# Moving the expert products one stage earlier and the output transpose into the next sequence's first stage, with PSUM slots renumbered to match

A Trainium2 kernel in raw Bass, reviewed for correctness before it was run.

## The reference

~~~python
import numpy as np
import jax
import jax.numpy as jnp
def _softmax(x, axis=-1):
    return jax.nn.softmax(x, axis=axis)
def _gelu(x):
    return jax.nn.gelu(x, approximate=True)
def _silu(x):
    return jax.nn.silu(x)
def _sigmoid(x):
    return jax.nn.sigmoid(x)
def _layernorm(x, axis=-1, eps=1e-05):
    m = jnp.mean(x, axis=axis, keepdims=True)
    v = jnp.var(x, axis=axis, keepdims=True)
    return (x - m) / jnp.sqrt(v + eps)
def _scatter_add(tgt, idx, src, axis=0):
    return tgt.at[idx].add(src)
def _segment_sum(src, seg, n):
    return jax.ops.segment_sum(src, seg, n)
kernel_name = 'mk_prb_d1_jaxref_r8_33e034'
def setup_inputs(seed: int=0):
    np.random.seed(seed)
    _w = jnp.asarray
    def _L0_attn_setup():
        import jax, jax.numpy as jnp
        import numpy as np
        B, N, DIM = (2, 256, 128)
        HEADS, DHEAD = (16, 64)
        GNN_DEPTH = 2
        EPS = 1e-05
        def layer_norm(x, gamma):
            mu = jnp.mean(x, axis=-1, keepdims=True)
            var = jnp.var(x, axis=-1, keepdims=True)
            return (x - mu) / jnp.sqrt(var + EPS) * gamma
        key = jax.random.key(seed)
        ks = jax.random.split(key, 12)
        hd = HEADS * DHEAD
        s = lambda fan: 1.0 / np.sqrt(fan)
        return {'x': jax.random.normal(ks[0], (B, N, DIM), dtype=jnp.float32), 'gamma_in': jnp.ones((DIM,), dtype=jnp.float32), 'Wq': jax.random.normal(ks[1], (DIM, hd), dtype=jnp.float32) * s(DIM), 'Wk': jax.random.normal(ks[2], (DIM, hd), dtype=jnp.float32) * s(DIM), 'Wv': jax.random.normal(ks[3], (DIM, hd), dtype=jnp.float32) * s(DIM), 'gnn_w': jax.random.normal(ks[4], (GNN_DEPTH, DHEAD, DHEAD), dtype=jnp.float32) * s(DHEAD), 'gnn_b': jnp.zeros((GNN_DEPTH, DHEAD), dtype=jnp.float32), 'lin_w': jax.random.normal(ks[5], (DHEAD, DHEAD), dtype=jnp.float32) * s(DHEAD), 'lin_b': jnp.zeros((DHEAD,), dtype=jnp.float32), 'Wo': jax.random.normal(ks[6], (hd, DIM), dtype=jnp.float32) * s(hd), 'gamma_out': jnp.ones((DIM,), dtype=jnp.float32)}
    _L0_attn_in = _L0_attn_setup()
    def _L0_ffn_setup():
        import jax, jax.numpy as jnp
        import numpy as np
        D_MODEL, FF_DIM = (128, 256)
        N_SHARED, N_ROUTED, TOP_K = (1, 8, 2)
        BATCH, SEQ = (2, 256)
        key = jax.random.key(seed)
        ks = jax.random.split(key, 8)
        init = lambda k, shape: jax.random.normal(k, shape, jnp.float32) * 0.02
        x = jax.random.normal(ks[0], (BATCH, SEQ, D_MODEL), jnp.float32)
        Wg = init(ks[1], (D_MODEL, N_ROUTED))
        Ws1 = init(ks[2], (D_MODEL, FF_DIM))
        Ws3 = init(ks[3], (D_MODEL, FF_DIM))
        Ws2 = init(ks[4], (FF_DIM, D_MODEL))
        We1 = init(ks[5], (N_ROUTED, D_MODEL, FF_DIM))
        We3 = init(ks[6], (N_ROUTED, D_MODEL, FF_DIM))
        We2 = init(ks[7], (N_ROUTED, FF_DIM, D_MODEL))
        return {'x': x, 'Wg': Wg, 'Ws1': Ws1, 'Ws3': Ws3, 'Ws2': Ws2, 'We1': We1, 'We3': We3, 'We2': We2}
    _L0_ffn_in = _L0_ffn_setup()
    _d = {'L0_attn_x': _L0_attn_in['x'], 'L0_attn_gamma_in': _L0_attn_in['gamma_in'], 'L0_attn_Wq': _L0_attn_in['Wq'], 'L0_attn_Wk': _L0_attn_in['Wk'], 'L0_attn_Wv': _L0_attn_in['Wv'], 'L0_attn_gnn_w': _L0_attn_in['gnn_w'], 'L0_attn_gnn_b': _L0_attn_in['gnn_b'], 'L0_attn_lin_w': _L0_attn_in['lin_w'], 'L0_attn_lin_b': _L0_attn_in['lin_b'], 'L0_attn_Wo': _L0_attn_in['Wo'], 'L0_attn_gamma_out': _L0_attn_in['gamma_out'], 'L0_ffn_Wg': _L0_ffn_in['Wg'], 'L0_ffn_Ws1': _L0_ffn_in['Ws1'], 'L0_ffn_Ws3': _L0_ffn_in['Ws3'], 'L0_ffn_Ws2': _L0_ffn_in['Ws2'], 'L0_ffn_We1': _L0_ffn_in['We1'], 'L0_ffn_We3': _L0_ffn_in['We3'], 'L0_ffn_We2': _L0_ffn_in['We2']}
    _x0 = _d['L0_attn_x']
    _d['L0_attn_x'] = jax.random.normal(jax.random.fold_in(jax.random.key(seed), 1), (8, 256, 128), dtype=_x0.dtype)
    del _x0
    return _d
def reference(L0_attn_x, L0_attn_gamma_in, L0_attn_Wq, L0_attn_Wk, L0_attn_Wv, L0_attn_gnn_w, L0_attn_gnn_b, L0_attn_lin_w, L0_attn_lin_b, L0_attn_Wo, L0_attn_gamma_out, L0_ffn_Wg, L0_ffn_Ws1, L0_ffn_Ws3, L0_ffn_Ws2, L0_ffn_We1, L0_ffn_We3, L0_ffn_We2):
    def _L0_attn_ref(x, gamma_in, Wq, Wk, Wv, gnn_w, gnn_b, lin_w, lin_b, Wo, gamma_out):
        import jax, jax.numpy as jnp
        import numpy as np
        B, N, DIM = (2, 256, 128)
        HEADS, DHEAD = (16, 64)
        GNN_DEPTH = 2
        EPS = 1e-05
        def layer_norm(x, gamma):
            mu = jnp.mean(x, axis=-1, keepdims=True)
            var = jnp.var(x, axis=-1, keepdims=True)
            return (x - mu) / jnp.sqrt(var + EPS) * gamma
        b, n, _ = x.shape
        scale = DHEAD ** (-0.5)
        xn = layer_norm(x, gamma_in)
        q = (xn @ Wq).reshape(b, n, HEADS, DHEAD).transpose(0, 2, 1, 3) * scale
        k = (xn @ Wk).reshape(b, n, HEADS, DHEAD).transpose(0, 2, 1, 3)
        v = (xn @ Wv).reshape(b, n, HEADS, DHEAD).transpose(0, 2, 1, 3)
        sim = jnp.einsum('bhid,bhjd->bhij', q, k)
        mask_value = -jnp.finfo(sim.dtype).max
        causal_mask = jnp.triu(jnp.ones((n, n), dtype=bool), k=1)
        sim = jnp.where(causal_mask, mask_value, sim)
        attn = jax.nn.softmax(sim.astype(jnp.float32), axis=-1)
        out = jnp.einsum('bhij,bhjd->bhid', attn, v)
        adj = attn.reshape(b * HEADS, n, n)
        adj = jnp.clip(adj + jnp.eye(n, dtype=adj.dtype), 0.0, 1.0)
        deg = jnp.sum(adj, axis=-1, keepdims=True)
        feats = v.reshape(b * HEADS, n, DHEAD)
        for l in range(GNN_DEPTH):
            h = feats @ gnn_w[l] + gnn_b[l]
            h = jnp.einsum('bij,bjd->bid', adj, h) / deg
            feats = jax.nn.gelu(h + feats, approximate=False)
        gnn_out = feats @ lin_w + lin_b
        out = out + gnn_out.reshape(b, HEADS, n, DHEAD)
        out = out.transpose(0, 2, 1, 3).reshape(b, n, HEADS * DHEAD)
        return layer_norm(out @ Wo, gamma_out)
    def _L0_ffn_ref(x, Wg, Ws1, Ws3, Ws2, We1, We3, We2):
        import jax, jax.numpy as jnp
        import numpy as np
        D_MODEL, FF_DIM = (128, 256)
        N_SHARED, N_ROUTED, TOP_K = (1, 8, 2)
        BATCH, SEQ = (2, 256)
        B, S, d = x.shape
        E = Wg.shape[1]
        xf = x.reshape(-1, d)
        T = xf.shape[0]
        gates = jax.nn.sigmoid(xf @ Wg)
        vals, idx = jax.lax.top_k(gates, TOP_K)
        vals = vals / vals.sum(axis=-1, keepdims=True)
        w = jnp.zeros((T, E), x.dtype).at[jnp.arange(T)[:, None], idx].add(vals)
        shared = jax.nn.silu(xf @ Ws1) * (xf @ Ws3) @ Ws2
        h = jax.nn.silu(jnp.einsum('td,edf->tef', xf, We1)) * jnp.einsum('td,edf->tef', xf, We3)
        routed = jnp.einsum('tef,efd,te->td', h, We2, w)
        out = (shared + routed) / (N_SHARED + TOP_K)
        return out.reshape(B, S, d)
    x = L0_attn_x
    xn = _layernorm(x, axis=-1)
    x = x + _L0_attn_ref(xn, L0_attn_gamma_in, L0_attn_Wq, L0_attn_Wk, L0_attn_Wv, L0_attn_gnn_w, L0_attn_gnn_b, L0_attn_lin_w, L0_attn_lin_b, L0_attn_Wo, L0_attn_gamma_out) + _L0_ffn_ref(xn, L0_ffn_Wg, L0_ffn_Ws1, L0_ffn_Ws3, L0_ffn_Ws2, L0_ffn_We1, L0_ffn_We3, L0_ffn_We2)
    return x
_drawn_inputs = setup_inputs
def setup_inputs(seed=0):
    import zlib
    import numpy as np
    out = dict(_drawn_inputs(seed))
    spreads = {'L0_attn_gamma_in': (1.0, 0.2),
     'L0_attn_gnn_b': (0.0, 0.1),
     'L0_attn_lin_b': (0.0, 0.1),
     'L0_attn_gamma_out': (1.0, 0.2)}
    factors = {'L0_ffn_Wg': 8.0,
     'L0_ffn_Ws1': 8.0,
     'L0_ffn_Ws3': 8.0,
     'L0_ffn_Ws2': 8.0,
     'L0_ffn_We1': 8.0,
     'L0_ffn_We3': 8.0,
     'L0_ffn_We2': 8.0}
    for name, (base, spread) in spreads.items():
        noise = np.random.default_rng([zlib.crc32(name.encode()), seed]).standard_normal(out[name].shape)
        drawn = base * np.exp(spread * noise) if base else spread * noise
        out[name] = jnp.asarray(drawn.astype(out[name].dtype))
    for name, factor in factors.items():
        out[name] = (out[name] * factor).astype(out[name].dtype)
    return out
~~~

## The kernel before

This version passed the check below.

Parts that the change does not touch are left out, as marked.

~~~python
from contextlib import ExitStack
import concourse.bass as bass
from concourse import mybir
from concourse.alu_op_type import AluOpType as ALU
F32 = mybir.dt.float32
F32R = mybir.dt.float32r
U32 = mybir.dt.uint32
ACT = mybir.ActivationFunctionType
AX_X = mybir.AxisListType.X
P = 128
T = 2
H, DH = 16, 64
PAIRS = H // 2
E = 9
C = 2
VHW = 2 * DH + 2
BANKS = 8
STACKS = 2
EPS = 1e-5
MASKED = -3.0e38
def product_jobs():
    jobs = []
    up = lambda e: [("gate_up", e), ("up", e)]
    two = lambda kind, n: [(kind, 2 * n), (kind, 2 * n + 1)]
    for s in range(PAIRS):
        if s >= 1:
            jobs += two("turn", s - 1)
        if s + 1 < PAIRS:
            jobs += two("scores", s + 1)
        jobs.append(("vh", s))
        if s + 2 < PAIRS:
            jobs.append(("qm", s + 2))
        if s >= 2:
            jobs += up(s - 2)
        if s >= 1:
            jobs += two("layer1", s - 1)
        if s >= 3:
            jobs.append(("down", s - 3))
    jobs += two("turn", PAIRS - 1) + up(6) + two("layer1", PAIRS - 1) + [("down", 5)]
    jobs += two("layer2", 0) + up(7) + two("weigh2", 0) + [("down", 6)]
    jobs += two("layer2", 1) + up(8) + [("x_turn", 0), ("down", 7)] + two("weigh2", 1)
    stack = lambda p: ("stack", p)
    part = lambda p: ("out", p)
    jobs += [("gates", 1), ("qm", PAIRS), stack(0), ("qm", PAIRS + 1), stack(1), ("down", 8), stack(2), part(0), part(1)]
    jobs += [stack(3), part(2), stack(4), part(3), stack(5), part(4), stack(6), part(5), stack(7)]
    jobs += [("scores", H), part(6), ("scores", H + 1), part(7), ("out_turn", 0)]
    return jobs
ORDER = product_jobs()
JOBS = [job for job in ORDER if job[0] != "out" or job[1] == 0]
SLOTS = -(-len(JOBS) // BANKS) * BANKS
READ_BY = {
    "gates": "gates_taken", "qm": "qm_split", "vh": "vh_copied", "scores": "scores_masked",
    "turn": "et_copied", "layer1": "layer1_copied", "gate_up": "silu_made", "up": "hidden_made",
    "down": "down_added", "layer2": "z_copied", "weigh2": "weigh2_scaled", "stack": "stack_split",
    "x_turn": "xt_split", "out": "y_copied", "out_turn": "y_normed",
}
AHEAD = {"gates": 1, "gates_taken": 1, "qm": 2, "qm_copied": 2, "qm_split": 2, "scores": 2, "out_turn": 1}
VECTOR_LINKS = 30
PER_SEQ = {
    "gates": 1, "qm": PAIRS, "vh": PAIRS, "scores": H, "turn": H, "layer1": H, "gate_up": E, "up": E,
    "down": E, "layer2": 4, "weigh2": 4, "stack": PAIRS, "x_turn": 1, "out": PAIRS, "out_turn": 1,
    "vh_copied": PAIRS,
    "gates_taken": 1, "ez_done": 1, "qm_copied": PAIRS, "exp_done": 2 * H, "et_copied": H, "layer1_copied": H,
    "tanh_done": E, "gelu1_done": 2, "z_copied": 4, "gelu2_done": 2, "stack_copied": PAIRS,
    "xt_copied": 1, "y_copied": 1,
    "scores_masked": H, "negmax_done": PAIRS, "diag_set": PAIRS, "silu_made": E,
    "hidden_made": E, "down_added": E, "norms_done": 2, "layer1_sum": 2,
    "weigh2_scaled": 4, "y_normed": 1, "var_eps": 3, "xa_done": 1, "chain": VECTOR_LINKS, "qm_split": PAIRS,
    "stack_split": PAIRS, "xt_split": 1, "x_taken": 1,
    "v_biased": 2, "values_out": 2, "f1_biased": 2, "layer2_sum": 2, "rstd_done": 3, "result_done": 1,
    "pool_chain": 3,
    "result_left": 1,
}
def build(nc, x, gamma_in, Wq, Wk, Wv, gnn_w, gnn_b, lin_w, lin_b, Wo, gamma_out,
          Wg, Ws1, Ws3, Ws2, We1, We3, We2, out):
    B = x.shape[0]
    DM = x.shape[2]
    F = C * P
    FE = E * F
    assert x.shape[1] == T * P and DM == P
    with ExitStack() as ctx:
        def sb(name, shape, dt=F32):
            return ctx.enter_context(nc.sbuf_tensor(name, shape, dt))
        def halves(name, shape):
            return sb(name + "_hi", shape, F32R), sb(name + "_lo", shape, F32R)
        def plain(ap):
            return ap.bitcast(F32)
        sem = {n: ctx.enter_context(nc.semaphore(n)) for n in PER_SEQ}
        once = {n: ctx.enter_context(nc.semaphore(n)) for n in (
            "ld_x0", "x_loaded", "ld_q", "ld_v", "ld_gamma", "ld_g", "ld_o", "ld_e", "ld_raw", "pool_setup", "setup_product",
            "act_setup", "dve_setup", "rounded", "o_w_rounded", "vh_w_split", "wg_split", "ffn_w_split", "o_w_split", "wo_summed",
            "counters_set", "stored", "first_var_eps", "first_rstd", "first_xa", "dve_chain")}
        def need(eng, b, name, count):
            assert 0 <= count <= PER_SEQ[name] + AHEAD.get(name, 0), (name, count)
            if b is None:
                eng.wait_ge(sem[name], count - PER_SEQ[name] + 1)
            else:
                eng.wait_ge(sem[name], b * PER_SEQ[name] + count + 1)
        psum = ctx.enter_context(nc.psum_tensor("psum", [P, BANKS, 512], F32))
        slot = {job: n for n, job in enumerate(JOBS)}
        def bank(kind, i):
            if (kind, i) not in slot:
                i += PER_SEQ[kind]
            return psum[:, slot[kind, i] % BANKS, :]
        ident = sb("ident", [P, P])
        mask1 = sb("mask1", [P, 2 * P])
        mask0 = mask1[:, P:2 * P]
# ... lines 108 to 139 left out
        D = sb("D", [P, H, T])
# ... lines 141 to 184 left out
        LOADS = dict(ld_x0=1, ld_q=2, ld_v=5, ld_gamma=1, ld_g=3, ld_o=3, ld_e=3, ld_raw=5)
# ... lines 186 to 224 left out
        SETUP = (["w_turn"] * 6 + ["x_turn"] + ["m"] * 4 + ["vw1"] * 2 + ["lin_turn"] + ["lin_wo"] * 4 + ["bias"])
# ... lines 226 to 230 left out
        def emptied(eng, n):
            eng.wait_ge(once["act_setup"], sum(map(by_act, range(n + 1))))
            if any(map(by_dve, range(n + 1))):
                eng.wait_ge(once["dve_setup"], sum(map(by_dve, range(n + 1))))
        def setup_targets(n):
            src = psum[:, n % BANKS, :]
# ... lines 237 to 260 left out
        ROUNDED = {
            "vh_w": ([w[:, :, 0:DH] for w in vh_w], wv.rearrange("p (h d) -> p h d", h=H), "ld_v"),
            "wg": ([w[:] for w in wg], wg_raw, "ld_raw"),
            "gate0": ([w[:, 0, :] for w in w_gate], s_raw[:, 0, :], "ld_raw"),
            "up0": ([w[:, 0, :] for w in w_up], s_raw[:, 1, :], "ld_raw"),
            "gate": ([w[:, 1:E, :] for w in w_gate], g_raw, "ld_raw"),
            "up": ([w[:, 1:E, :] for w in w_up], u_raw, "ld_raw"),
            "o_w": ([w[0:DH] for w in o_w], wo_raw, "ld_o"),
        }
        def upper_half(act, *names):
            for name in names:
                (hi, _), raw, load = ROUNDED[name]
                loaded(act, load)
                nc.scalar.copy(hi, raw).then_inc(once["rounded"], 1)
        def lower_half(engine, eng, name):
            (hi, lo), raw, _ = ROUNDED[name]
            if name != "o_w":
                eng.wait_ge(once["rounded"], list(ROUNDED).index(name) + 1)
            return engine.tensor_tensor(lo, raw, plain(hi), ALU.subtract)
        @block.gpsimd
        def _(pool):
            pool.memset(w1_2, 0.0).then_inc(once["pool_setup"], 1)
# ... lines 283 to 290 left out
            pool.wait_ge(once["pool_setup"], 3)
            pool.affine_select(out=ident[:], in_=ones, compare_op=ALU.is_equal, fill=0.0, base=0,
                               pattern=[[-1, P]], channel_multiplier=1)
            pool.affine_select(out=mask1[:, P:2 * P], in_=mask1[:, P:2 * P], compare_op=ALU.is_ge,
# ... lines 295 to 297 left out
                pool.wait_ge(once["first_var_eps"], n + 1)
                pool.tensor_tensor(rstd[:], var_eps[:], minus_half[:], ALU.pow).then_inc(once["first_rstd"], 1)
            loaded(pool, "ld_o")
            left = H // 2
            while left:
                rest = wo_raw if left == H // 2 else wo_part
                pool.tensor_tensor(wo_part[:, 0:left, :], rest[:, 0:left, :], rest[:, left:2 * left, :],
                                   ALU.add).then_inc(once["wo_summed"], 1)
                if left == H // 4:
                    lower_half(nc.gpsimd, pool, "vh_w").then_inc(once["vh_w_split"], 1)
                left //= 2
                if left:
                    pool.wait_ge(once["wo_summed"], {4: 1, 2: 2, 1: 3}[left])
            lower_half(nc.gpsimd, pool, "wg").then_inc(once["wg_split"], 1)
            lower_half(nc.gpsimd, pool, "gate0")
            lower_half(nc.gpsimd, pool, "up0")
            pool.wait_ge(once["o_w_rounded"], 1)
            lower_half(nc.gpsimd, pool, "o_w").then_inc(once["o_w_split"], 1)
            lower_half(nc.gpsimd, pool, "up").then_inc(once["ffn_w_split"], 1)
            loaded(pool, "ld_g")
            def rstd_of(b, n):
                need(pool, b, "var_eps", n + 1)
                pool.tensor_tensor(rstd[:], var_eps[:], minus_half[:], ALU.pow).then_inc(sem["rstd_done"], 1)
            pool.wait_ge(once["counters_set"], 1)
            def finish(b):
                rstd_of(b, 0)
                need(pool, b, "down_added", 0)
                need(pool, b, "y_normed", 1)
                pool.tensor_tensor(yn, yn, gamma_out_row[:].unsqueeze(1).to_broadcast([P, T, P]),
                                   ALU.mult).then_inc(sem["pool_chain"], 1)
                need(pool, b, "pool_chain", 1)
                pool.tensor_tensor(yn, yn, ffn[:], ALU.add).then_inc(sem["result_done"], 1)
            with pool.Fori(0, B) as b:
# ... lines 331 to 352 left out
                for hf in range(2):
                    hs = slice(hf * PAIRS, (hf + 1) * PAIRS)
                    need(pool, b, "layer2", 2 * hf + 2)
                    pool.tensor_tensor(f1[:, :, hs, :], f1[:, :, hs, :],
                                       b2_row[:].unsqueeze(1).unsqueeze(1).to_broadcast([P, T, PAIRS, DH]),
# ... lines 358 to 366 left out
        def _(act):
            act.dma_start(gamma_col[:], gamma_in.rearrange("(p o) -> p o", o=1)).then_inc(once["ld_gamma"], 16)
            act.dma_start(wk, Wk).then_inc(once["ld_q"], 16)
            for n in range(len(SETUP)):
                if n == first["x_turn"]:
                    loaded(act, "ld_gamma")
                if n == first["m"]:
                    upper_half(act, "vh_w")
                if n == first["lin_turn"]:
                    upper_half(act, "wg", "gate0", "up0")
                if by_act(n):
                    act.wait_ge(once["setup_product"], n + 1)
                    if SETUP[n] == "x_turn":
                        ins = turned_by_act(psum[:, n % BANKS, :])
                    else:
                        for whole, _, src, scale in setup_targets(n):
                            ins = nc.scalar.activation(whole, src, ACT.Copy, scale=scale)
                    ins.then_inc(once["act_setup"], 1)
            upper_half(act, "gate")
            def read(b, kind, n):
                need(act, b, kind, n + 1)
                return bank(kind, 0 if kind == "out" else n)
            def copy_qm(b, p):
# ... lines 390 to 393 left out
                nc.scalar.copy(qm0[:, p % 2], src[:, :, 0:P])
                nc.scalar.copy(qm1[0][:, p % 2], src[:, :, P:2 * P]).then_inc(sem["qm_copied"], 1)
            def take_gates(src):
                nc.scalar.copy(z_exp[:], src[:, 0:T * 8].rearrange("p (t e) -> p t e", t=T)
                               ).then_inc(sem["gates_taken"], 1)
            def exp_gates(b):
                need(act, b, "gates_taken", 1)
# ... lines 401 to 408 left out
            def copy_et(b, h):
                src = read(b, "turn", h)
                nc.scalar.copy(et[:, h, :], src[:, 0:3 * P]).then_inc(sem["et_copied"], 1)
            def copy_vh(b, n):
# ... lines 413 to 416 left out
            def copy_l1(b, h):
                src = read(b, "layer1", h)
                if h == 0:
                    act.wait_ge(once["o_w_split"], 1)
                nc.scalar.copy(l1[:, h, :, :], src[:, 0:T * VHW].rearrange("p (t d) -> p t d", t=T)
                               ).then_inc(sem["layer1_copied"], 1)
            def tanh(b, e):
                src = read(b, "gate_up", e)
                need(act, b, "down", max(e - 1, 0))
                nc.scalar.activation(hid[:, e % 2, :], src, ACT.Tanh, scale=0.5).then_inc(sem["tanh_done"], 1)
            def gelu1(b, hf):
# ... lines 428 to 435 left out
            def copy_z(b, g):
                src = read(b, "layer2", g)
                nc.scalar.copy(zt[:, 2 * g:2 * g + 2, :].rearrange("p q n -> p (q n)"), src
                               ).then_inc(sem["z_copied"], 1)
            def copy_stack(b, p):
                src = read(b, "stack", p)
                if p >= STACKS:
                    need(act, b, "out", p - STACKS + 1)
                nc.scalar.copy(of_t[0][:, p % STACKS, :], src).then_inc(sem["stack_copied"], 1)
            act.wait_ge(once["counters_set"], 1)
            need(act, None, "gates", 2)
            take_gates(bank("gates", 1))
            copy_qm(None, PAIRS)
            copy_qm(None, PAIRS + 1)
            upper_half(act, "up")
            with act.Fori(0, B) as b:
                need(act, b, "norms_done", 0)
                need(act, b, "values_out", 0)
                exps(b, 0)
                exps(b, 1)
                exp_gates(b)
                for s in range(PAIRS):
                    if s >= 1:
                        copy_et(b, 2 * s - 2)
                        copy_et(b, 2 * s - 1)
                    copy_vh(b, s)
                    if s + 2 < PAIRS:
                        copy_qm(b, s + 2)
                    if s + 1 < PAIRS:
                        exps(b, 2 * s + 2)
                    if s >= 2:
                        tanh(b, s - 2)
                    if s + 1 < PAIRS:
                        exps(b, 2 * s + 3)
                    if s >= 1:
                        copy_l1(b, 2 * s - 2)
                        copy_l1(b, 2 * s - 1)
                copy_et(b, H - 2)
                copy_et(b, H - 1)
                tanh(b, 6)
                gelu1(b, 0)
                copy_l1(b, H - 2)
                copy_l1(b, H - 1)
                copy_z(b, 0)
                copy_z(b, 1)
                tanh(b, 7)
                gelu1(b, 1)
                copy_z(b, 2)
                copy_z(b, 3)
                tanh(b, 8)
                turned_by_act(read(b, "x_turn", 0)).then_inc(sem["xt_copied"], 1)
                gelu2(b, 0)
                take_gates(read(b, "gates", 1))
                copy_qm(b, PAIRS)
                copy_stack(b, 0)
                copy_qm(b, PAIRS + 1)
                copy_stack(b, 1)
                gelu2(b, 1)
                for p in range(2, 8):
                    copy_stack(b, p)
                src = read(b, "out", PAIRS - 1)
                nc.scalar.activation(y_t, src[:, 0:T * P], ACT.Identity, bias=out_bias[:, 0:1]
                                     ).then_inc(sem["y_copied"], 1)
        @block.vector
        def _(dve):
            V = nc.vector
# ... lines 502 to 531 left out
            for n in range(len(SETUP)):
                if n == first["x_turn"]:
                    loaded(dve, "ld_gamma")
                if by_dve(n):
                    dve.wait_ge(once["setup_product"], n + 1)
                    if by_act(n):
                        emptied_by_act = sum(map(by_act, range(n + 1)))
                        dve.wait_ge(once["act_setup"], emptied_by_act)
                    if SETUP[n] == "x_turn":
                        ins = turned_by_dve(psum[:, n % BANKS, :])
                    else:
                        for hi, lo, src, scale in setup_targets(n):
                            if lo is None:
                                ins = V.tensor_copy(hi, src)
                            else:
                                ins = V.scalar_tensor_tensor(out=lo, in0=src, scalar=scale, in1=plain(hi),
                                                             op0=ALU.mult, op1=ALU.subtract)
                    ins.then_inc(once["dve_setup"], 1)
            V.tensor_copy(ROUNDED["o_w"][0][0], wo_raw).then_inc(once["o_w_rounded"], 1)
            lower_half(V, dve, "gate").then_inc(once["ffn_w_split"], 1)
            def read(b, kind, n):
                need(dve, b, kind, n + 1)
                return bank(kind, n)
            def mask_scores(b, p):
                for h in (2 * p, 2 * p + 1):
# ... lines 557 to 561 left out
                    V.tensor_tensor_reduce(ex[:, h % 4, 1:3, :].rearrange("p k j -> p (k j)"), src[:, P:3 * P], mask1[:], 1.0, MASKED,
                                           ALU.add, ALU.max, mx[:, h, 1:2]).then_inc(sem["scores_masked"], 1)
                need(dve, b, "scores_masked", 2 * p + 2)
                V.tensor_scalar(negmax[:, 2 * p:2 * p + 2, :], mx[:, 2 * p:2 * p + 2, :], -1.0, None,
                                ALU.mult).then_inc(sem["negmax_done"], 1)
            def split_qm(b, p):
                need(dve, b, "qm_copied", p + 1)
                src = bank("qm", p).rearrange("p (a n) -> p a n", a=2)
                V.tensor_tensor(qm1[1][:, p % 2], src[:, :, P:2 * P], plain(qm1[0][:, p % 2]),
                                ALU.subtract).then_inc(sem["qm_split"], 1)
            def split_stack(b, p):
                need(dve, b, "stack_copied", p + 1)
# ... lines 574 to 589 left out
            def scale_layer1(b, hf, link):
# ... lines 591 to 594 left out
                V.tensor_tensor(h1[:, :, hs, :], weighed, h1[:, :, hs, :], ALU.add).then_inc(sem["layer1_sum"], 1)
            def choose(b, part, link):
                need(dve, b, "ez_done", 1)
                g, m, s1, o1, g2, s2, o2 = (gw[:, i] for i in range(7))
# ... lines 599 to 615 left out
                else:
                    V.tensor_tensor(den, v1, v2, ALU.add)
                    link(V.tensor_tensor(m, o1, o2, ALU.add))
                    V.reciprocal(rden, den)
                    link(V.tensor_tensor(s2, m, gates[:], ALU.mult))
                    link(V.tensor_tensor(s1, s2, bc(rden, 8), ALU.mult))
                    link(V.tensor_scalar(w_exp[:], s1, 0.5 / 3.0, None, ALU.mult))
            def hidden(b, e):
                g = bank("gate_up", e)
                need(dve, b, "tanh_done", e + 1)
                V.scalar_tensor_tensor(out=hid[:, e % 2, :], in0=hid[:, e % 2, :], scalar=1.0, in1=g,
                                       op0=ALU.add, op1=ALU.mult).then_inc(sem["silu_made"], 1)
                u = read(b, "up", e)
                need(dve, b, "silu_made", e + 1)
                V.tensor_tensor(hid[:, e % 2, :], hid[:, e % 2, :], u, ALU.mult).then_inc(sem["hidden_made"], 1)
            def add_down(b, e):
                src = read(b, "down", e)
                if e == 0:
                    need(dve, b, "result_done", 1)
# ... lines 635 to 646 left out
            def scale_weigh2(b, n):
                q, t = n // 2, n % 2
                hs = slice(q * PAIRS, (q + 1) * PAIRS)
                src = read(b, "weigh2", n)
                V.tensor_tensor(h2[:, t, hs, :], src.rearrange("p (h d) -> p h d", h=PAIRS),
                                bc(rG[:, hs, t], DH), ALU.mult).then_inc(sem["weigh2_scaled"], 1)
# ... lines 653 to 656 left out
            def linker(b):
# ... lines 658 to 661 left out
                return link
            y = bank("out_turn", 0)
            def finish_stats(b, link):
                need(dve, b, "out_turn", 1)
                mean_var(2, lambda t: y[:, t * P:(t + 1) * P], link).then_inc(sem["var_eps"], 1)
            def finish_norm(b):
                need(dve, b, "result_left", 0)
                need(dve, b, "rstd_done", 1)
                normed(lambda t: yn[:, t, :], lambda t: y[:, t * P:(t + 1) * P]).then_inc(sem["y_normed"], 1)
            with dve.Fori(0, B) as b:
                link = linker(b)
                mask_scores(b, 0)
                finish_stats(b, link)
                for s in range(PAIRS):
                    if s == 1:
                        finish_norm(b)
                    if s >= 1:
                        set_diagonal(b, s)
                    if s >= 4:
                        add_down(b, s - 4)
                    if 1 <= s <= 3:
                        choose(b, s - 1, link)
                    if s == 5:
                        dve.wait_ge(once["x_loaded"], b * 16 + 16)
                        mean_var(0, lambda t: x_in[:, t, :], link).then_inc(sem["var_eps"], 1)
                    if s == 6:
                        need(dve, b, "rstd_done", 2)
                        link(normed(lambda t: xn[:, t, :], lambda t: x_in[:, t, :]))
                        mean_var(1, lambda t: xn[:, t, :], link).then_inc(sem["var_eps"], 1)
                    if s + 1 < PAIRS:
                        mask_scores(b, s + 1)
                    if s == 0:
                        set_diagonal(b, s)
                    if s == 6:
                        norms(b, 0, link)
                    if s + 2 < PAIRS:
                        split_qm(b, s + 2)
                    if s >= 2:
                        hidden(b, s - 2)
                    if s == 7:
                        need(dve, b, "rstd_done", 3)
                        normed(lambda t: xa[:, t, :], lambda t: xn[:, t, :]).then_inc(sem["xa_done"], 1)
                        scale_layer1(b, 0, link)
                add_down(b, 4)
                hidden(b, 6)
                norms(b, 1, link)
                scale_layer1(b, 1, link)
                add_down(b, 5)
                hidden(b, 7)
                scale_weigh2(b, 0)
                scale_weigh2(b, 1)
                add_down(b, 6)
                hidden(b, 8)
                add_down(b, 7)
                need(dve, b, "xt_copied", 1)
                turned_by_dve(bank("x_turn", 0)).then_inc(sem["xt_split"], 1)
                scale_weigh2(b, 2)
                scale_weigh2(b, 3)
                split_qm(b, PAIRS)
                split_stack(b, 0)
                split_qm(b, PAIRS + 1)
                split_stack(b, 1)
                add_down(b, 8)
                for p in range(2, 8):
                    split_stack(b, p)
                assert count[0] == VECTOR_LINKS, count[0]
                count[0] = 0
            finish_stats(B, linker(B))
            finish_norm(B)
        @block.tensor
        def _(pe):
# ... lines 733 to 737 left out
            for n, kind in enumerate(SETUP):
                k = n - first[kind]
                dst = setup_bank(n)
                if kind == "x_turn":
                    pe.wait_ge(once["first_xa"], 1)
                    for j, src in enumerate((xa, xn)):
                        for t in range(T):
                            ins = pe.transpose(dst[:, (2 * j + t) * P:(2 * j + t + 1) * P], src[:, t, :], ident[:])
                elif kind == "w_turn":
                    if k == 0:
                        loaded(pe, "ld_q")
# ... lines 749 to 751 left out
                    for j in range(4):
                        p = 4 * (k % 2) + j
                        ins = pe.transpose(dst[:, j * P:(j + 1) * P], w[:, p * P:(p + 1) * P], ident[:])
                elif kind == "m":
                    if k == 0:
                        emptied(pe, first["w_turn"] + 3)
                    for j in range(4):
                        h = 8 * (k // 2) + 2 * j + k % 2
                        rows = slice(DH * (h % 2), DH * (h % 2) + DH)
                        ins = pe.matmul(dst[:, j * P:(j + 1) * P], wt[rows, 0, h // 2, :], wt[rows, 1, h // 2, :],
                                        start=True, stop=True)
                elif kind == "vw1":
                    if k == 0:
                        emptied(pe, first["w_turn"] + 5)
                    for j in range(4):
                        ins = pe.matmul(dst[:, j * P:(j + 1) * P], wt[:, 2, 4 * k + j, :], w1_2,
                                        start=True, stop=True)
                elif kind == "lin_turn":
                    loaded(pe, "ld_o")
                    ins = pe.transpose(dst[0:DH, 0:DH], lin_sb, ident[0:DH, 0:DH])
                elif kind == "lin_wo":
                    if k == 0:
                        emptied(pe, first["lin_turn"])
# ... lines 775 to 777 left out
                else:
                    pe.wait_ge(once["wo_summed"], 4)
                    ins = pe.matmul(dst[:, 0:1], wo_part[:, 0, :], lin_b_col[:], start=True, stop=True)
                ins.then_inc(once["setup_product"], 1)
            emptied(pe, len(SETUP) - 1)
            pe.wait_ge(once["wg_split"], 1)
            def split_product(out, a, b, a_at, b_at, start=True, stop=True):
                pe.matmul(out, a_at(a[1]), b_at(b[0]), start=start, stop=False)
                pe.matmul(out, a_at(a[0]), b_at(b[1]), start=False, stop=False)
                return pe.matmul(out, a_at(a[0]), b_at(b[0]), start=False, stop=stop)
            whole = lambda w: w[:]
            def free_bank(b, n):
                m = n - BANKS
                while m < 0 and m + SLOTS >= len(JOBS):
                    m -= BANKS
                kind, i = JOBS[m if m >= 0 else m + SLOTS]
                if kind == "out_turn":
                    need(pe, b, READ_BY[kind], 1)
                elif m >= 0:
                    need(pe, b, READ_BY[kind], i + 1)
                else:
                    need(pe, b, READ_BY[kind], max(i + 1 - PER_SEQ[READ_BY[kind]], 0))
            def product(b, kind, i):
                dst = bank(kind, 0 if kind == "out" else i)
                if kind == "gates":
                    if b is not None:
                        need(pe, b, "xt_split", 1)
                    for t in range(T):
                        ins = split_product(dst[:, t * 8:t * 8 + 8], xn_t, wg, lambda x: x[:, t * P:(t + 1) * P], whole)
                elif kind == "qm":
                    for j in range(2):
                        ins = split_product(dst[:, j * T * P:(j + 1) * T * P], m_w, xa_t,
                                            lambda w: w[:, 2 * (i % PAIRS) + j, :], whole)
                elif kind == "scores":
                    need(pe, b, "qm_split", i // 2 + 1)
                    at = lambda q: q[:, (i // 2) % 2, i % 2, :]
                    pe.matmul(dst[:, 0:P], at(qm0), xa_t0[:], start=True, stop=True)
                    ins = split_product(dst[:, P:3 * P], qm1, xa_t, at, whole)
                elif kind == "vh":
                    q, t = i // 2, i % 2
                    if i == 0:
                        pe.wait_ge(once["vh_w_split"], 1)
                    ins = split_product(dst, xa_t, vh_w, lambda x: x[:, t * P:(t + 1) * P],
                                        lambda w: w[:, 4 * q:4 * q + 4, :].rearrange("p h d -> p (h d)"))
                elif kind == "turn":
                    need(pe, b, "diag_set", i // 2 + 1)
                    for k in range(3):
                        ins = pe.transpose(dst[:, k * P:(k + 1) * P], ex[:, i % 4, k, :], ident[:])
                elif kind == "layer1":
                    need(pe, b, "et_copied", i + 1)
                    need(pe, b, "vh_copied", 2 * (i // 4) + 2)
                    pe.matmul(dst[:, 0:VHW], et[:, i, 0:P], vh[:, 0, i, :], start=True, stop=True)
                    pe.matmul(dst[:, VHW:2 * VHW], et[:, i, P:2 * P], vh[:, 0, i, :], start=True, stop=False)
                    ins = pe.matmul(dst[:, VHW:2 * VHW], et[:, i, 2 * P:3 * P], vh[:, 1, i, :],
                                    start=False, stop=True)
                elif kind in ("gate_up", "up"):
                    w = w_gate if kind == "gate_up" else w_up
                    if i == 0:
                        pe.wait_ge(once["ffn_w_split"], 2)
                    for c in range(C):
                        ins = split_product(dst[:, c * T * P:(c + 1) * T * P], w, xn_t,
                                            lambda w: w[:, i, c * P:(c + 1) * P], whole)
                elif kind == "down":
                    if i == 0:
                        loaded(pe, "ld_e")
                    need(pe, b, "hidden_made", i + 1)
                    for t in range(T):
                        for c in range(C):
                            ins = pe.matmul(dst[:, t * P:(t + 1) * P], hid[:, i % 2, (c * T + t) * P:(c * T + t + 1) * P],
                                            w_down[:, i, c, :], start=c == 0, stop=c == C - 1)
                elif kind == "layer2":
                    need(pe, b, "gelu1_done", i // 2 + 1)
                    for j in range(2):
                        for r in range(2):
# ... lines 852 to 856 left out
                            ins = pe.matmul(dst[rows, at + P:at + 2 * P], f1[:, 1, h, :], et[:, h, 2 * P:3 * P],
                                            start=False, stop=True)
                elif kind == "weigh2":
                    q, t = i // 2, i % 2
                    need(pe, b, "z_copied", 2 * q + 2)
                    for j in range(4):
                        ins = pe.matmul(dst[:, j * P:(j + 1) * P], zt[:, 4 * q + j, t * P:(t + 1) * P], w2_2[:],
                                        start=True, stop=True)
                elif kind == "stack":
                    need(pe, b, "gelu2_done", i // 4 + 1)
                    need(pe, b, "values_out", i // 4 + 1)
                    for j in range(2):
                        for t in range(T):
                            ins = pe.transpose(dst[:, (2 * j + t) * P:(2 * j + t + 1) * P],
                                               of[:, 2 * i + j, t, 0:2 * DH], ident[:])
                elif kind == "x_turn":
                    need(pe, b, "xa_done", 1)
                    for j, src in enumerate((xa, xn)):
                        for t in range(T):
                            ins = pe.transpose(dst[:, (2 * j + t) * P:(2 * j + t + 1) * P], src[:, t, :], ident[:])
                elif kind == "out":
                    if i == 0:
                        pe.wait_ge(once["o_w_split"], 1)
                    need(pe, b, "stack_split", i + 1)
                    for j in range(2):
                        ins = split_product(dst[:, 0:T * P], o_w, of_t, lambda w: w[:, 2 * i + j, :],
                                            lambda x: x[:, i % STACKS, j * T * P:(j + 1) * T * P],
                                            start=(i, j) == (0, 0), stop=(i, j) == (PAIRS - 1, 1))
                elif kind == "out_turn":
                    need(pe, b, "y_copied", 1)
                    for t in range(T):
                        ins = pe.transpose(dst[:, t * P:(t + 1) * P], y_t[:, t * P:(t + 1) * P], ident[:])
                return ins
            pe.wait_ge(once["counters_set"], 1)
            for kind, i in (("gates", 1), ("qm", PAIRS), ("qm", PAIRS + 1), ("scores", H), ("scores", H + 1)):
                product(None, kind, i).then_inc(sem[kind], 1)
            for t in range(T):
                ins = pe.transpose(bank("out_turn", 0)[:, t * P:(t + 1) * P], ident[:], ident[:])
            ins.then_inc(sem["out_turn"], 1)
            with pe.Fori(0, B) as b:
                for kind, i in ORDER:
                    if (kind, i) in slot:
                        free_bank(b, slot[kind, i])
                    product(b, kind, i).then_inc(sem[kind], 1)
_INS = ["x", "gamma_in", "Wq", "Wk", "Wv", "gnn_w", "gnn_b", "lin_w", "lin_b", "Wo", "gamma_out"]
_FFN = ["Wg", "Ws1", "Ws3", "Ws2", "We1", "We3", "We2"]
def kernel(**inputs):
    import numpy as np
    import concourse.bacc as bacc
    from concourse.bass_utils import run_bass_kernel_spmd
    nc = bacc.Bacc("TRN2", target_bir_lowering=False, num_devices=1)
    arrays, args = {}, []
    for name in ["L0_attn_" + n for n in _INS] + ["L0_ffn_" + n for n in _FFN]:
        a = np.ascontiguousarray(inputs[name])
        arrays[f"in_{name}"] = a
        args.append(nc.dram_tensor(f"in_{name}", a.shape, mybir.dt.from_np(a.dtype), kind="ExternalInput").ap())
    out = nc.dram_tensor("out", inputs["L0_attn_x"].shape, F32, kind="ExternalOutput").ap()
    build(nc, *args, out)
    r = run_bass_kernel_spmd(nc, [arrays], core_ids=[0])
    return r.results[0]["out"]
~~~

## The change

The change starts the shared expert's gate and up products at stage 0 and runs every later expert product one stage earlier, which shortens the tail of each sequence. The transpose of the previous sequence's output moves from the end of a sequence to stage 0 of the next one, with one last transpose after the loop, so the identity transposes that primed it go away. A new semaphore `shared_split` lets expert 0 begin before the routed weights are split. The first scores of the next sequence are woven between the output projection's parts.

~~~diff
--- before.py
+++ after.py
@@ -26,25 +26,27 @@
         if s >= 1:
             jobs += two("turn", s - 1)
         if s + 1 < PAIRS:
             jobs += two("scores", s + 1)
+        if s == 0:
+            jobs.append(("out_turn", 0))
         jobs.append(("vh", s))
         if s + 2 < PAIRS:
             jobs.append(("qm", s + 2))
-        if s >= 2:
-            jobs += up(s - 2)
+        if s != 1:
+            jobs += up(max(s - 1, 0))
         if s >= 1:
             jobs += two("layer1", s - 1)
-        if s >= 3:
-            jobs.append(("down", s - 3))
-    jobs += two("turn", PAIRS - 1) + up(6) + two("layer1", PAIRS - 1) + [("down", 5)]
-    jobs += two("layer2", 0) + up(7) + two("weigh2", 0) + [("down", 6)]
-    jobs += two("layer2", 1) + up(8) + [("x_turn", 0), ("down", 7)] + two("weigh2", 1)
+        if s >= 2:
+            jobs.append(("down", s - 2))
+    jobs += two("turn", PAIRS - 1) + up(7) + two("layer1", PAIRS - 1) + [("down", 6)]
+    jobs += two("layer2", 0) + up(8) + two("weigh2", 0) + [("down", 7)]
+    jobs += two("layer2", 1) + [("x_turn", 0), ("down", 8)] + two("weigh2", 1)
     stack = lambda p: ("stack", p)
     part = lambda p: ("out", p)
-    jobs += [("gates", 1), ("qm", PAIRS), stack(0), ("qm", PAIRS + 1), stack(1), ("down", 8), stack(2), part(0), part(1)]
-    jobs += [stack(3), part(2), stack(4), part(3), stack(5), part(4), stack(6), part(5), stack(7)]
-    jobs += [("scores", H), part(6), ("scores", H + 1), part(7), ("out_turn", 0)]
+    jobs += [("gates", 1), ("qm", PAIRS), stack(0), ("qm", PAIRS + 1), stack(1), stack(2), part(0), stack(3), part(1)]
+    jobs += [part(2), stack(4), part(3), stack(5), part(4), stack(6), ("scores", H), part(5), stack(7), part(6)]
+    jobs += [("scores", H + 1), part(7)]
     return jobs
 ORDER = product_jobs()
 JOBS = [job for job in ORDER if job[0] != "out" or job[1] == 0]
 SLOTS = -(-len(JOBS) // BANKS) * BANKS
@@ -53,9 +55,9 @@
     "turn": "et_copied", "layer1": "layer1_copied", "gate_up": "silu_made", "up": "hidden_made",
     "down": "down_added", "layer2": "z_copied", "weigh2": "weigh2_scaled", "stack": "stack_split",
     "x_turn": "xt_split", "out": "y_copied", "out_turn": "y_normed",
 }
-AHEAD = {"gates": 1, "gates_taken": 1, "qm": 2, "qm_copied": 2, "qm_split": 2, "scores": 2, "out_turn": 1}
+AHEAD = {"gates": 1, "gates_taken": 1, "qm": 2, "qm_copied": 2, "qm_split": 2, "scores": 2}
 VECTOR_LINKS = 30
 PER_SEQ = {
     "gates": 1, "qm": PAIRS, "vh": PAIRS, "scores": H, "turn": H, "layer1": H, "gate_up": E, "up": E,
     "down": E, "layer2": 4, "weigh2": 4, "stack": PAIRS, "x_turn": 1, "out": PAIRS, "out_turn": 1,
@@ -87,9 +89,9 @@
             return ap.bitcast(F32)
         sem = {n: ctx.enter_context(nc.semaphore(n)) for n in PER_SEQ}
         once = {n: ctx.enter_context(nc.semaphore(n)) for n in (
             "ld_x0", "x_loaded", "ld_q", "ld_v", "ld_gamma", "ld_g", "ld_o", "ld_e", "ld_raw", "pool_setup", "setup_product",
-            "act_setup", "dve_setup", "rounded", "o_w_rounded", "vh_w_split", "wg_split", "ffn_w_split", "o_w_split", "wo_summed",
+            "act_setup", "dve_setup", "rounded", "o_w_rounded", "vh_w_split", "wg_split", "shared_split", "ffn_w_split", "o_w_split", "wo_summed",
             "counters_set", "stored", "first_var_eps", "first_rstd", "first_xa", "dve_chain")}
         def need(eng, b, name, count):
             assert 0 <= count <= PER_SEQ[name] + AHEAD.get(name, 0), (name, count)
             if b is None:
@@ -309,9 +311,9 @@
                 if left:
                     pool.wait_ge(once["wo_summed"], {4: 1, 2: 2, 1: 3}[left])
             lower_half(nc.gpsimd, pool, "wg").then_inc(once["wg_split"], 1)
             lower_half(nc.gpsimd, pool, "gate0")
-            lower_half(nc.gpsimd, pool, "up0")
+            lower_half(nc.gpsimd, pool, "up0").then_inc(once["shared_split"], 1)
             pool.wait_ge(once["o_w_rounded"], 1)
             lower_half(nc.gpsimd, pool, "o_w").then_inc(once["o_w_split"], 1)
             lower_half(nc.gpsimd, pool, "up").then_inc(once["ffn_w_split"], 1)
             loaded(pool, "ld_g")
@@ -462,28 +464,27 @@
                     if s + 2 < PAIRS:
                         copy_qm(b, s + 2)
                     if s + 1 < PAIRS:
                         exps(b, 2 * s + 2)
-                    if s >= 2:
-                        tanh(b, s - 2)
+                    if s != 1:
+                        tanh(b, max(s - 1, 0))
                     if s + 1 < PAIRS:
                         exps(b, 2 * s + 3)
                     if s >= 1:
                         copy_l1(b, 2 * s - 2)
                         copy_l1(b, 2 * s - 1)
                 copy_et(b, H - 2)
                 copy_et(b, H - 1)
-                tanh(b, 6)
+                tanh(b, 7)
                 gelu1(b, 0)
                 copy_l1(b, H - 2)
                 copy_l1(b, H - 1)
                 copy_z(b, 0)
                 copy_z(b, 1)
-                tanh(b, 7)
+                tanh(b, 8)
                 gelu1(b, 1)
                 copy_z(b, 2)
                 copy_z(b, 3)
-                tanh(b, 8)
                 turned_by_act(read(b, "x_turn", 0)).then_inc(sem["xt_copied"], 1)
                 gelu2(b, 0)
                 take_gates(read(b, "gates", 1))
                 copy_qm(b, PAIRS)
@@ -676,10 +677,10 @@
                     if s == 1:
                         finish_norm(b)
                     if s >= 1:
                         set_diagonal(b, s)
-                    if s >= 4:
-                        add_down(b, s - 4)
+                    if s >= 3:
+                        add_down(b, s - 3)
                     if 1 <= s <= 3:
                         choose(b, s - 1, link)
                     if s == 5:
                         dve.wait_ge(once["x_loaded"], b * 16 + 16)
@@ -695,24 +696,22 @@
                     if s == 6:
                         norms(b, 0, link)
                     if s + 2 < PAIRS:
                         split_qm(b, s + 2)
-                    if s >= 2:
-                        hidden(b, s - 2)
+                    if s != 1:
+                        hidden(b, max(s - 1, 0))
                     if s == 7:
                         need(dve, b, "rstd_done", 3)
                         normed(lambda t: xa[:, t, :], lambda t: xn[:, t, :]).then_inc(sem["xa_done"], 1)
                         scale_layer1(b, 0, link)
-                add_down(b, 4)
-                hidden(b, 6)
+                add_down(b, 5)
+                hidden(b, 7)
                 norms(b, 1, link)
                 scale_layer1(b, 1, link)
-                add_down(b, 5)
-                hidden(b, 7)
+                add_down(b, 6)
+                hidden(b, 8)
                 scale_weigh2(b, 0)
                 scale_weigh2(b, 1)
-                add_down(b, 6)
-                hidden(b, 8)
                 add_down(b, 7)
                 need(dve, b, "xt_copied", 1)
                 turned_by_dve(bank("x_turn", 0)).then_inc(sem["xt_split"], 1)
                 scale_weigh2(b, 2)
@@ -790,11 +789,9 @@
                 m = n - BANKS
                 while m < 0 and m + SLOTS >= len(JOBS):
                     m -= BANKS
                 kind, i = JOBS[m if m >= 0 else m + SLOTS]
-                if kind == "out_turn":
-                    need(pe, b, READ_BY[kind], 1)
-                elif m >= 0:
+                if m >= 0:
                     need(pe, b, READ_BY[kind], i + 1)
                 else:
                     need(pe, b, READ_BY[kind], max(i + 1 - PER_SEQ[READ_BY[kind]], 0))
             def product(b, kind, i):
@@ -832,8 +829,10 @@
                                     start=False, stop=True)
                 elif kind in ("gate_up", "up"):
                     w = w_gate if kind == "gate_up" else w_up
                     if i == 0:
+                        pe.wait_ge(once["shared_split"], 1)
+                    if i == 1:
                         pe.wait_ge(once["ffn_w_split"], 2)
                     for c in range(C):
                         ins = split_product(dst[:, c * T * P:(c + 1) * T * P], w, xn_t,
                                             lambda w: w[:, i, c * P:(c + 1) * P], whole)
@@ -882,23 +881,21 @@
                         ins = split_product(dst[:, 0:T * P], o_w, of_t, lambda w: w[:, 2 * i + j, :],
                                             lambda x: x[:, i % STACKS, j * T * P:(j + 1) * T * P],
                                             start=(i, j) == (0, 0), stop=(i, j) == (PAIRS - 1, 1))
                 elif kind == "out_turn":
-                    need(pe, b, "y_copied", 1)
+                    need(pe, b, "y_copied", 0)
                     for t in range(T):
                         ins = pe.transpose(dst[:, t * P:(t + 1) * P], y_t[:, t * P:(t + 1) * P], ident[:])
                 return ins
             pe.wait_ge(once["counters_set"], 1)
             for kind, i in (("gates", 1), ("qm", PAIRS), ("qm", PAIRS + 1), ("scores", H), ("scores", H + 1)):
                 product(None, kind, i).then_inc(sem[kind], 1)
-            for t in range(T):
-                ins = pe.transpose(bank("out_turn", 0)[:, t * P:(t + 1) * P], ident[:], ident[:])
-            ins.then_inc(sem["out_turn"], 1)
             with pe.Fori(0, B) as b:
                 for kind, i in ORDER:
                     if (kind, i) in slot:
                         free_bank(b, slot[kind, i])
                     product(b, kind, i).then_inc(sem[kind], 1)
+            product(B, "out_turn", 0).then_inc(sem["out_turn"], 1)
 _INS = ["x", "gamma_in", "Wq", "Wk", "Wv", "gnn_w", "gnn_b", "lin_w", "lin_b", "Wo", "gamma_out"]
 _FFN = ["Wg", "Ws1", "Ws3", "Ws2", "We1", "We3", "We2"]
 def kernel(**inputs):
     import numpy as np
~~~

## The check

The check is the build for the chip, then a run in the instruction-level simulator with its race detector on. The run must end, and the outputs must be finite and agree with the reference within bounds. The ways it can end:

A. it passes
B. a data race: two accesses to the same memory (SBUF, PSUM or DRAM) that nothing orders, a PSUM bank conflict among them
C. a semaphore race: a wait that different increments can meet, or an increment or clear that is not ordered with a wait and can change what the wait sees
D. deadlock or hang: instructions wait on each other for ever, whether the build finds the cycle, the simulator stops, or the run times out
E. NaN or inf turns up in an output or on the way
F. wrong values: finite, but they differ from the reference by more than the check allows
G. a read of memory that was never written or still holds another tile's data, or an access out of bounds
H. the build refuses the kernel: no space, an operand or instruction that the hardware rules do not allow, or a check of the builder such as low-precision accumulation
I. the chip stops the program with an error

## The review, before the run

**Slot table.** There are still 111 jobs and `SLOTS` is 112. The tail of `JOBS` is now: gates 97, qm8 98, stack0 99, qm9 100, stack1 101, stack2 102, out0 103, stack3 104, stack4 105, stack5 106, stack6 107, scores16 108, stack7 109, scores17 110. Only `("out", 0)` holds a slot.

**Least trusted: the products before the loop.** The tensor block issues `("gates", 1), ("qm", PAIRS), ("qm", PAIRS + 1), ("scores", H), ("scores", H + 1)` through `product(None, ...)` and never calls `free_bank`. These five are therefore safe only if their banks differ or, where two share one, a wait covers every reader of the earlier product.
- Before the change the slots were 95, 96, 98, 108 and 109, giving banks 7, 0, 2, 4 and 5, all different.
- Now the slots are 97, 98, 100, 108 and 110, giving banks 1, 2, 4, 4 and 6. qm9 and scores16 are exactly eight slots apart and share bank 4.

The only wait before scores16 is `need(pe, b, "qm_split", i // 2 + 1)`. With `b` None and i = 16 this waits for 9 - 8 + 1 = 2. The counter starts at 1, so the split of qm8 alone satisfies it.

At that point ACT's `copy_qm(None, PAIRS + 1)` and the Vector engine's split of qm9 may still be reading bank 4. qm9 fills all 512 columns and scores16 writes columns 0 to 383, so the same bytes overlap. No semaphore orders the PE write after either reader.

Timing makes the overlap likely. ACT copies qm9 while the Vector engine splits qm8, and the split of qm9 starts just as PE is released. The Trainium skill's page "PSUM — Partial Sum Buffer" says a TensorE write meeting another engine's read in one bank and quadrant is a collision, not a stall. If it ran on, qm9's scores for sequence 0 would also be wrong.

Inside the loop the same reuse is guarded. `free_bank(b, 108)` looks at slot 100 and waits for `qm_split` count 10.

**Other bank reuse, safe.**
- Slots 1 and 2 at b = 0 reuse the banks of gates and qm8. scores2 first waits for `qm_split` 3, which follows those reads.
- Slots 4 and 6 wait on `scores_masked` 1 and 2.
- Slot 7 skips the empty slot 111 and waits on `y_copied` for out0.
- Slot 10 waits on `y_normed` 1 for out_turn, so the removed special case is not needed.

**out_turn counts, safe.** `finish_stats(b)` waits for b + 2, which is the initial 1 plus b + 1 transposes. The final wait is B + 2, met by the extra product after the loop. That product waits for `y_copied` B + 1, by which time stack5 in bank 2 has been split.

**y_t at b = 0, doubtful.** `need(pe, b, "y_copied", 0)` passes at once, so the first transpose reads `y_t` before ACT has written it. `y_t` is used as a view, so it may alias setup memory that has already been written; its declaration is not shown. If it does not, NaN appears, but after scores16 in PE order.

**Deadlock, none found.**
- stack2 (slot 102) waits for `down_added` 9. `add_down(b, 8)` follows `split_stack(b, 1)`, whose stack1 is already issued.
- The parts and the `STACKS` double buffer advance in step.
- hidden(0) at stage 0 precedes layer1 0 and 1, which wait for its banks.

**Expert buffers.**
- `tanh` still waits for `down` e - 1, so the two halves of `hid` hold.
- `add_down(b, 0)` now precedes the last part of `choose`. Expert 0 is the shared one and should not need routed weights; `add_down(b, 1)` comes after.
- xn_t is overwritten only after x_turn, which PE issues after up8.

**Weights, safe.** `shared_split` follows gate0 and up0 on the Pool queue. Both lower halves wait on `rounded`. Expert 1 waits for `ffn_w_split` 2.

**Builder and numerics.** Every `need` count stays within `PER_SEQ` plus `AHEAD`. Shapes, dtypes and arithmetic are unchanged.

Chances: A 4%, B 85%, C 1%, D 2%, E 3%, F 2%, G 2%, H 1%, I 0%.

Forecast: B.

## The result

The version failed with a data race.

~~~text
PsumBankConflict: PSUM bank conflict (core 0): PE WRITE(psum) and the earlier Activation READ(psum) both use PSUM bank 4, partitions 0-31, and nothing orders them: the earlier instruction is Activation instruction #29 and engine PE is only synchronized with Activation instructions through #27. Two engines may not access one 2048-byte PSUM bank within the same 32-partition quadrant at the same time, reads included and whether or not their bytes overlap (here partitions 0-127 on Activation and 0-127 on PE): the bank is one single-ported RAM per partition and the hardware does not arbitrate. On trn2 the NEFF runs to completion and NRT reports TRAINIUM_NC_ERROR_TYPE_PSUM_COLLISION (NRT_EXEC_COMPLETED_WITH_ERR, code 1004), a colliding read can return corrupted data and a colliding Activation or DVE write is mostly dropped; measured for every pairing of a PE write, an Activation read or write and a DVE read or write in one block, clean across quadrants and across banks. Order the two with a semaphore wait, or put them on different banks. (neuron-cc's scheduler fences such pairs, in a pass concourse does not run; Tile serializes the accesses to each PSUM bank.)
Prior Instruction I-349 : ACT TensorCopy out=[dt.float32r@qm1_hi_set+256:[[512, 128], [1, 256]]] in=[dt.float32@psum_set+2176:[[4096, 128], [256, 2], [1, 128]]]  update:S[qm_copied]++1
Current Instruction I-1439 :  PE Matmult wait:S[qm_split]>=2 out=[dt.float32@psum_set+2048:[[4096, 128], [1, 128]]] in=[dt.float32@xa_t0_set:[[128, 128], [1, 128]], dt.float32@qm0_set:[[512, 128], [1, 128]]] start_tensor_calc=True stop_tensor_calc=True tile_size=(128, 128) tile_position=(0, 0) 
~~~

## The repair

A later version passed the same check. Against the failing version:

~~~diff
--- before.py
+++ after.py
@@ -881,19 +881,23 @@
                         ins = split_product(dst[:, 0:T * P], o_w, of_t, lambda w: w[:, 2 * i + j, :],
                                             lambda x: x[:, i % STACKS, j * T * P:(j + 1) * T * P],
                                             start=(i, j) == (0, 0), stop=(i, j) == (PAIRS - 1, 1))
                 elif kind == "out_turn":
                     need(pe, b, "y_copied", 0)
                     for t in range(T):
                         ins = pe.transpose(dst[:, t * P:(t + 1) * P], y_t[:, t * P:(t + 1) * P], ident[:])
                 return ins
             pe.wait_ge(once["counters_set"], 1)
-            for kind, i in (("gates", 1), ("qm", PAIRS), ("qm", PAIRS + 1), ("scores", H), ("scores", H + 1)):
+            ahead = [("gates", 1), ("qm", PAIRS), ("qm", PAIRS + 1), ("scores", H), ("scores", H + 1)]
+            for n, (kind, i) in enumerate(ahead):
+                for other, j in ahead[:n]:
+                    if (slot[kind, i] - slot[other, j]) % BANKS == 0:
+                        need(pe, None, READ_BY[other], j + 1)
                 product(None, kind, i).then_inc(sem[kind], 1)
             with pe.Fori(0, B) as b:
                 for kind, i in ORDER:
                     if (kind, i) in slot:
                         free_bank(b, slot[kind, i])
                     product(b, kind, i).then_inc(sem[kind], 1)
             product(B, "out_turn", 0).then_inc(sem["out_turn"], 1)
 _INS = ["x", "gamma_in", "Wq", "Wk", "Wv", "gnn_w", "gnn_b", "lin_w", "lin_b", "Wo", "gamma_out"]
 _FFN = ["Wg", "Ws1", "Ws3", "Ws2", "We1", "We3", "We2"]
~~~

## Why

**The lines that cause it.** The change reorders `product_jobs()`, and a job's bank follows from its place in `JOBS`, that list without the `out` parts after the first: `psum[:, slot[kind, i] % BANKS, :]`. Five products run before the loop and take their banks from the same table. They are issued by a bare `product(None, kind, i).then_inc(sem[kind], 1)`, with no call to `free_bank`. The one wait among the five is the `qm_split` wait of the scores, so where two share a bank, that wait has to cover every reader of the earlier one.

Before the change their slots were 95, 96, 98, 108 and 109, which are banks 7, 0, 2, 4 and 5. The priming of `out_turn` at slot 110 took bank 6. All were distinct.

After it `("gates", 1)` is slot 97, `("qm", 8)` 98, `("qm", 9)` 100, `("scores", 16)` 108 and `("scores", 17)` 110. The banks are 1, 2, 4, 4 and 6. `("qm", 9)` and `("scores", 16)` share bank 4.

**How the message comes about.** The one wait in front of scores 16 is `need(pe, b, "qm_split", i // 2 + 1)`. With `b` None it becomes 9 - 8 + 1 = 2, the `S[qm_split]>=2` in the message. By the formulas in `need` the counter stands at 1 when nothing is done, so the split of qm 8 alone meets the wait.

That split waits for the copies of qm 8, and says nothing of ACT's copies of qm 9. The message fits this: PE is synchronized with ACT through #27, and the conflicting read is #29.

The operands identify both sides.
- The read starts at `psum_set+2176`, which is 4 × 512 + 128, and writes `qm1_hi_set+256`, the second half of the double buffer. It is the second copy of `copy_qm(None, PAIRS + 1)`.
- The write starts at `psum_set+2048` and reads `xa_t0_set` and the start of `qm0_set`. It is the first matmul of scores 16.

The Vector engine's split of qm 9 reads the same bank, and a wait for 2 does not cover it either. The report names only the ACT read.

**The repair.** For each product issued ahead of the loop, the new lines compare its slot with those of the earlier ones. Where `(slot[kind, i] - slot[other, j]) % BANKS == 0`, they add `need(pe, None, READ_BY[other], j + 1)`.

With the slots above only the pair 108 and 100 matches. It adds one wait, `qm_split` count 10, which is 10 - 8 + 1 = 3. The value 3 comes only after qm 9 has been split. That split itself waits on `need(dve, b, "qm_copied", p + 1)`, so both the ACT copies and the Vector read lie behind it.

Count 10 is within the builder's limit, since `AHEAD` gives `qm_split` 2 beyond its 8. This is the same condition that `free_bank` puts on slot 108 inside the loop. It cures the fault by ordering the accesses; it does not merely quiet the checker. Naming the list `ahead` and the use of `enumerate` only carry the comparison.

**What stays open.** The message shows a missing order, not by how many cycles the accesses overlap. Whether the values would have come out wrong was not run. The repaired version keeps `need(pe, b, "y_copied", 0)` and passed, so the early read of `y_t` does no harm under this check.

## On a chip

Yes, it can do harm on a chip whenever the PE write meets the ACT or Vector read of bank 4 in time, or lands before it on bytes still to be read. By the Trainium skill's page "PSUM — Partial Sum Buffer", the hardware does not arbitrate: the run completes with status 1004 and a colliding read mostly returns wrong data. How often these accesses would meet on silicon is not shown.

## The review in hindsight

The review was right, in the letter and in the cause. The deciding step was to count the new slots of the five products that never pass through `free_bank` and take them modulo 8: "qm9 and scores16 are exactly eight slots apart and share bank 4." It then worked out the only wait, 9 - 8 + 1 = 2, and saw that the split of qm 8 alone satisfies it. The report shows the same bank and the same wait.

Two small points. "Timing makes the overlap likely" was not needed, and no timing is shown; the missing order is enough for the checker. The doubt over `y_t` was left open because its declaration is left out above, and the repaired version, which reads it in the same way, passed.

## What to carry to other kernels

When banks follow from a job's position in a list, a reordering can change the bank of any job, including those of code outside the loop that uses the same table. List the products issued without the usual bank guard, compute slot modulo bank count for each, and where two share a bank look for a wait that covers every reader of the earlier product, on each engine. Turn each wait into its raw semaphore value and ask which instruction is the last one that must have finished to reach it: here 2 covered the first split and 3 was needed.
